# A change to a kernel

A Trainium2 kernel in raw Bass. Each change is traced through the code before it is run; then its result is given, and at the end why.

## The inputs

From the reference program:

~~~python
kernel_name = 'mk_macaron_d1_jaxref_r8_d97eaf'
_drawn_inputs = setup_inputs
def setup_inputs(seed: int=0):
    np.random.seed(seed)
    _w = jnp.asarray
    def _L0_attn_setup():
        import jax, jax.numpy as jnp
        import numpy as np
        HIDDEN = 128
        TILE = 128
        key = jax.random.key(seed)
        ks = jax.random.split(key, 9)
        B, S, D = (2, 512, HIDDEN)
        s = 1.0 / np.sqrt(D)
        return {'batch': jax.random.normal(ks[0], (B, S, D), jnp.float32), 'Wq': jax.random.normal(ks[1], (D, D), jnp.float32) * s, 'bq': jax.random.normal(ks[2], (D,), jnp.float32) * 0.01, 'Wk': jax.random.normal(ks[3], (D, D), jnp.float32) * s, 'bk': jax.random.normal(ks[4], (D,), jnp.float32) * 0.01, 'Wv': jax.random.normal(ks[5], (D, D), jnp.float32) * s, 'bv': jax.random.normal(ks[6], (D,), jnp.float32) * 0.01, 'Wo': jax.random.normal(ks[7], (D, D), jnp.float32) * s, 'bo': jax.random.normal(ks[8], (D,), jnp.float32) * 0.01}
    _L0_attn_in = _L0_attn_setup()
    def _L0_ffn_setup():
        import jax, jax.numpy as jnp
        import numpy as np
        TOP_K = 2
        E = 8
        D = 128
        F = 256
        B, S = (2, 128)
        key = jax.random.key(seed)
        ks = jax.random.split(key, 8)
        sc = 0.02
        return {'x_bsD': jax.random.normal(ks[0], (B, S, D), dtype=jnp.float32), 'router_DE': jax.random.normal(ks[1], (D, E), dtype=jnp.float32) * sc, 'w_in_shared_FD': jax.random.normal(ks[2], (F, D), dtype=jnp.float32) * sc, 'w_out_shared_DF': jax.random.normal(ks[3], (D, F), dtype=jnp.float32) * sc, 'w_swiglu_FD': jax.random.normal(ks[4], (F, D), dtype=jnp.float32) * sc, 'w_in_eDF': jax.random.normal(ks[5], (E, D, F), dtype=jnp.float32) * sc, 'w_swiglu_eDF': jax.random.normal(ks[6], (E, D, F), dtype=jnp.float32) * sc, 'w_out_eFD': jax.random.normal(ks[7], (E, F, D), dtype=jnp.float32) * sc}
    _L0_ffn_in = _L0_ffn_setup()
    _d = {'L0_attn_batch': _L0_attn_in['batch'], 'L0_attn_Wq': _L0_attn_in['Wq'], 'L0_attn_bq': _L0_attn_in['bq'], 'L0_attn_Wk': _L0_attn_in['Wk'], 'L0_attn_bk': _L0_attn_in['bk'], 'L0_attn_Wv': _L0_attn_in['Wv'], 'L0_attn_bv': _L0_attn_in['bv'], 'L0_attn_Wo': _L0_attn_in['Wo'], 'L0_attn_bo': _L0_attn_in['bo'], 'L0_ffn_router_DE': _L0_ffn_in['router_DE'], 'L0_ffn_w_in_shared_FD': _L0_ffn_in['w_in_shared_FD'], 'L0_ffn_w_out_shared_DF': _L0_ffn_in['w_out_shared_DF'], 'L0_ffn_w_swiglu_FD': _L0_ffn_in['w_swiglu_FD'], 'L0_ffn_w_in_eDF': _L0_ffn_in['w_in_eDF'], 'L0_ffn_w_swiglu_eDF': _L0_ffn_in['w_swiglu_eDF'], 'L0_ffn_w_out_eFD': _L0_ffn_in['w_out_eFD']}
    _x0 = _d['L0_attn_batch']
    _d['L0_attn_batch'] = jax.random.normal(jax.random.fold_in(jax.random.key(seed), 1), (16, 512, 128), dtype=_x0.dtype)
    del _x0
    return _d
def setup_inputs(seed=0):
    import zlib
    import numpy as np
    out = dict(_drawn_inputs(seed))
    spreads = {}
    factors = {'L0_attn_bq': 8.0,
     'L0_attn_bk': 8.0,
     'L0_attn_bv': 5.242,
     'L0_attn_bo': 5.433,
     'L0_ffn_router_DE': 8.0,
     'L0_ffn_w_in_shared_FD': 6.836,
     'L0_ffn_w_out_shared_DF': 6.76,
     'L0_ffn_w_swiglu_FD': 6.826,
     'L0_ffn_w_in_eDF': 8.0,
     'L0_ffn_w_swiglu_eDF': 8.0,
     'L0_ffn_w_out_eFD': 8.0}
    for name, (base, spread) in spreads.items():
        noise = np.random.default_rng([zlib.crc32(name.encode()), seed]).standard_normal(out[name].shape)
        drawn = base * np.exp(spread * noise) if base else spread * noise
        out[name] = jnp.asarray(drawn.astype(out[name].dtype))
    for name, factor in factors.items():
        out[name] = (out[name] * factor).astype(out[name].dtype)
    return out
~~~

## The kernel

This version passes the check below. Parts that the changes do not touch are left out, as marked.

~~~python
from contextlib import ExitStack
import concourse.bass as bass
from concourse import mybir
F32 = mybir.dt.float32
F32R = mybir.dt.float32r
BF16 = mybir.dt.bfloat16
I32 = mybir.dt.int32
U32 = mybir.dt.uint32
ACT = mybir.ActivationFunctionType
ALU = mybir.AluOpType
AXX = mybir.AxisListType.X
P = 128
BT = 4
TOPK = 2
# ... lines 15 to 17 left out
    def __init__(self, eng, sem, n=0):
        self.eng, self.sem, self.n = eng, sem, n
    def did(self, ins):
        ins.then_inc(self.sem, 1)
        self.n += 1
        return ins
    def mark(self):
        return self.sem, self.n
    def settle(self):
        self.eng.wait_ge(self.sem, self.n)
def macaron(nc, batch, wq, bq, wk, bk, wv, bv, wo, bo, router, w_in_sh, w_out_sh, w_sw_sh,
            w_in_e, w_sw_e, w_out_e, out):
    B, S, D = batch.shape
    E, _, F = w_in_e.shape
    N = B * S
    T = N // P
    NB = T // BT
    W = BT * P
# ... lines 36 to 38 left out
    CAP = N + 2 * P
    SLOTS = 8
    XB = 10
    NT = TOPK * T // 2 + E - 1
# ... lines 43 to 51 stand in the diff
    ROW = D + 2
    PADS = TOPK * N
    SCALE = float(D) ** -0.5
    SENT = BT * TOPK * 16
    RB = 4
# ... lines 57 to 63 stand in the diff
    FIRST_OF = {lo: g for g, (lo, hi) in enumerate(GROUPS)}
    x_t = batch.rearrange("b (j p) d -> p (b j) d", p=P)
    out_t = out.rearrange("b (j p) d -> p (b j) d", p=P)
    pairs = nc.dram_tensor("pairs", [E * CAP + DUMMY * 2 * P, ROW], F32).ap()
    results = nc.dram_tensor("results", [PADS + (E + DUMMY) * 2 * P, D], F32).ap()
    results_t = results[0:PADS, :].rearrange("(k t p) d -> p k t d", k=TOPK, p=P)
    with ExitStack() as ctx:
        def sb(name, shape, dt=F32, mem=ctx):
            return mem.enter_context(nc.sbuf_tensor(name, shape, dt))
        def sem(name):
            return ctx.enter_context(nc.semaphore(name))
# ... lines 75 to 77 left out
        X = sb("X", [P, T, D])
# ... lines 79 to 89 left out
        ident = sb("ident", [P, P])
        before = sb("before", [P, P], BF16)
# ... lines 92 to 98 stand in the diff
        eps_c = sb("eps_c", [P, 1])
# ... lines 100 to 120 stand in the diff
        TNH = sb("TNH", [P, 2, BT, TOPK])
        HOT = sb("HOT", [P, BT, TOPK, E])
# ... lines 123 to 139 left out
        y_loaded = sems("y_loaded", 2)
        yf_loaded = sems("yf_loaded", YBUFS)
# ... lines 142 to 144 left out
        y_sent = sems("y_sent", XB)
        stored = sems("stored", 2)
# ... lines 147 to 153 left out
        def x_block(b):
            return X[:, BT * b:BT * b + BT, :]
# ... lines 156 to 159 left out
        block = ctx.enter_context(nc.Block())
# ... lines 161 to 181 left out
        def dve_top(dve, st, n):
# ... lines 183 to 185 left out
            for j in range(BT):
                ins = dve.max(TOP[:, n % 2, j, :], SC[:, j, :])
            ins.then_inc(k["topped"], 1)
        def dve_pick(dve, st, n):
            dve.wait_ge(k["topped"], n + 1)
            for j in range(BT):
                ins = dve.max_index(TOPI[:, j, :], TOP[:, n % 2, j, :], SC[:, j, :])
# ... lines 193 to 201 left out
            st.did(dve.tensor_tensor(CUMB[:, :, :], HOTB[:, 1:BT + 1, :], HOTB[:, 0:BT, :], ALU.add))
            st.settle()
            dve.tensor_tensor(CUMB[:, 2:BT, :], CUMB[:, 2:BT, :], CUMB[:, 0:BT - 2, :], ALU.add).then_inc(k["picked"], 1)
# ... lines 205 to 213 stand in the diff
            st.settle()
            with nc.allow_low_precision(reason="row numbers: whole, below 2^24"):
                dve.tensor_reduce(POS[:, buf, :, :], PICK[:, :, :, :], AXX, ALU.add).then_inc(k["placed"], 1)
        def pool_scatter(pool, n, buf, pay, sent):
# ... lines 218 to 220 left out
            for j in range(BT):
                for c in range(TOPK):
                    pool.indirect_dma_start(pairs, bass.IndirectOffsetOnAxis(ap=POS[:, buf, j, c:c + 1], axis=0),
# ... lines 224 to 285 stand in the diff
            st.did(dve.tensor_tensor(packed[:, :, :], to[0:1, 3 * P:3 * P + NTAB].rearrange("a (r u) -> a r u", u=SLOTS),
                                     places[:, :].unsqueeze(1).to_broadcast([1, NW, SLOTS]), ALU.mult))
            st.did(dve.tensor_copy(row_of[:, :], to[0:1, 2 * P:2 * P + NTAB]))
# ... lines 289 to 297 stand in the diff
            pads = [sp.alloc_register(f"pad{ffn}_{e}") for e in range(E)]
            sp.reg_load(pads, pad_at[0:1, :])
# ... lines 300 to 302 left out
            sp.wait_ge(k["padded"], 16 * E * (ffn + 1))
        with ExitStack() as mem:
            PAY = sb("PAY1", [P, RB, TOPK, BT, ROW], mem=mem)
# ... lines 306 to 319 left out
            ST = sb("ST1", [P, T, 6], mem=mem)
            MV = sb("MV1", [P, T, 2], mem=mem)
# ... lines 322 to 324 left out
            def _(sp):
                for g in range(2):
                    lo, hi = GROUPS[g]
                    sp.dma_start(X[:, BT * lo:BT * hi, :], x_t[:, BT * lo:BT * hi, :]).then_inc(x_loaded[g], 16)
                small = k["small_loaded"]
                sp.dma_start(wst[:, 0:2, :], w_in_sh.rearrange("(c p) d -> p c d", p=P)).then_inc(small, 16)
                sp.dma_start(wst[:, 2:4, :], w_sw_sh.rearrange("(c p) d -> p c d", p=P)).then_inc(small, 16)
                sp.dma_start(wst[:, 4:6, :].rearrange("p c d -> p (c d)"), w_out_sh).then_inc(small, 16)
                for n, w in enumerate((wq, wk, wv, wo)):
                    sp.dma_start(wqo[:, n, :], w).then_inc(small, 16)
                for g in range(2, len(GROUPS)):
                    lo, hi = GROUPS[g]
                    sp.dma_start(X[:, BT * lo:BT * hi, :], x_t[:, BT * lo:BT * hi, :]).then_inc(x_loaded[g], 16)
                sp.wait_ge(k["consts"], 1)
                sp.dma_start(pairs[E * CAP:E * CAP + DUMMY * 2 * P, :].rearrange("(e p) r -> p e r", p=P),
                             pad_rows[:, :, :]).then_inc(k["pads_written"], 16)
                st3 = stage[:, :].rearrange("p (e g f) -> p e g f", e=E, g=2)
                sp.dma_start(st3[:, :, 0, :], w_in_e.rearrange("e d f -> d e f")).then_inc(k["weights_loaded"], 16)
                sp.dma_start(st3[:, :, 1, :], w_sw_e.rearrange("e d f -> d e f")).then_inc(k["weights_loaded"], 16)
                sp.dma_start(WOE[:, :].rearrange("p (e c d) -> p e c d", e=E, c=FC),
                             w_out_e.rearrange("e (c p) d -> p e c d", p=P)).then_inc(k["weights_loaded"], 16)
                sp.wait_ge(k["weights_loaded"], 48)
                sp_pad(sp, 0)
            @block.gpsimd
            def _(pool):
                st = Steps(pool, pool_s)
                for m, v in ((ident, 0.0), (before, 1.0), (ones, 1.0), (HOTB, 0.0), (eps_c, EPS)):
                    ins = pool.memset(m[tuple(slice(None) for _ in m.shape)], v)
# ... lines 353 to 356 left out
                st.did(pool.affine_select(out=ident[:, :], in_=ident[:, :], compare_op=ALU.not_equal, fill=1.0,
                                          base=0, pattern=[[-1, P]], channel_multiplier=1))
                st.did(pool.affine_select(out=before[:, :], in_=before[:, :], compare_op=ALU.is_gt, fill=0.0,
                                          base=0, pattern=[[1, P]], channel_multiplier=-1))
                st.did(pool.iota(ints[:, E:2 * E], pattern=[[1, E]], base=0, channel_multiplier=0))
                st.did(pool.iota(ints[:, 0:E], pattern=[[CAP, E]], base=0, channel_multiplier=0))
                st.did(pool.iota(dest[:, :, :], pattern=[[N, TOPK], [P, T]], base=0, channel_multiplier=1))
# ... lines 364 to 370 stand in the diff
                st.did(pool.iota(ints[:, :], pattern=[[P, 2 * E]], base=PADS + 2 * E * P, channel_multiplier=1))
# ... lines 372 to 388 stand in the diff
                    if j == 0:
                        pool.wait_ge(k["normed"], b + 1)
                    pool.tensor_copy(PAY[:, b % RB, 1, j, 0:D], PAY[:, b % RB, 0, j, 0:D]).then_inc(k["pay1"], 1)
                def scatter(n, c):
                    b, j = n // BT, n % BT
                    if j == 0 and c == 0:
                        pool.wait_ge(k["gated"], b + 1)
                        pool.wait_ge(k["placed"], b + 1)
                    if c == 1:
                        pool.wait_ge(k["pay1"], n + 1)
                    pool.indirect_dma_start(
                        pairs, bass.IndirectOffsetOnAxis(ap=POS[:, b % RB, j, c:c + 1], axis=0),
                        PAY[:, b % RB, c, j, :], None).then_inc(scattered1[b % RB], 16)
# ... lines 402 to 466 left out
            def _(dve):
# ... lines 468 to 556 left out
                for i in range(-2, NB + 3):
# ... lines 558 to 573 left out
                    if 0 <= i + 1 < NB:
                        low(i + 1)
                        gate(i + 1)
# ... lines 577 to 583 stand in the diff
                        shared_weights()
# ... lines 585 to 595 left out
            def _(pe):
# ... lines 597 to 701 left out
        def dve_shared_step(dve, i, lo, hi, KH, KL, SSG, HID):
            if lo <= i + 2 < hi:
                b = i + 2
                dve.wait_ge(k["xt_high"], NB - WOVEN + b + 1)
                dve.tensor_tensor(KL[:, b % 2, :], XTR[:, W * b:W * (b + 1)], KH[:, b % 2, :].bitcast(F32),
                                  ALU.subtract).then_inc(k["kept_split"], 1)
            if lo <= i + 1 < hi:
                b = i + 1
                for c in range(FC):
                    dve.wait_ge(k[f"silu{c}"], NB - WOVEN + b + 1)
                    dve.tensor_tensor(HID[:, b % 2, c * W:(c + 1) * W], bank[3 + 2 * c][:, :], SSG[:, c, :], ALU.mult)\
# ... lines 713 to 721 stand in the diff
                mem = ctx if ffn else own
                XS = sb(f"XS{ffn}", [P, XB, 2, ROW], mem=mem)
# ... lines 724 to 730 left out
                halves = 2 * WOVEN if ffn else 0
# ... lines 732 to 734 left out
                tile_at, half_at = [], []
# ... lines 736 to 744 left out
                def half_of(n):
                    return EARLY + half_at.index(n) // 2, half_at.index(n) % 2
# ... lines 747 to 757 stand in the diff
                    return (done + i) // XB
                class Numbers:
# ... lines 760 to 769 left out
                    def ahead(self, i):
# ... lines 771 to 773 left out
                    def expert(self, i):
                        return self.eng.snap(self.numbers[i % 4], min_val=0, max_val=E - 1)
                @block.vector
                def _(dve):
# ... lines 778 to 790 left out
                    def low(n):
                        dve.wait_ge(k["xs_high"], past + n + 1)
                        x = half_x(n) if is_half(n) else bank[tile_at[n] % 2][:, 0:2 * P]
                        dve.tensor_tensor(XSL[:, n % 2, :], x, XSH[:, n % 2, :].bitcast(F32),
                                          ALU.subtract).then_inc(k["xs_low"], 1)
# ... lines 796 to 801 stand in the diff
                           .then_inc(k["half_added"], 1)
                    no.ahead(0)
                    dve.wait_ge(xs_loaded[slot(0)], 16 * (turns(0) + 1))
                    weights(0)
# ... lines 806 to 815 stand in the diff
                            low(i + 2)
# ... lines 817 to 824 left out
                def _(pool):
                    for i in range(NT):
                        u = slot(i)
                        pool.wait_ge(k["e_out"], done + i + 1)
                        for j in range(2):
# ... lines 830 to 840 stand in the diff
                    sp.wait_ge(k["table_done"], ffn + 1)
                    for r in range(NW):
                        sp.reg_load(rows, row_of[0:1, r * SLOTS:(r + 1) * SLOTS])
                        if r == 0:
                            sp.wait_ge(k["shared_added"], NB + EARLY if ffn else NB)
                            sent = scattered2 if ffn else scattered1
                            for n, s in enumerate(sent):
                                sp.wait_ge(s, SENT * len(range(n, NB, len(sent))))
                        for u in range(min(SLOTS, NT - r * SLOTS)):
                            row = sp.snap(rows[u], min_val=0, max_val=E * CAP + (DUMMY - 1) * 2 * P)
                            i = r * SLOTS + u
                            if turns(i):
# ... lines 853 to 870 stand in the diff
                        if j == 0:
                            act.wait_ge(xs_loaded[slot(i)], 16 * (turns(i) + 1))
                        act.activation(XG[:, i % 2, j, :], XS[:, slot(i), j, 0:D], ACT.Copy,
                                       scale=XS[:, slot(i), j, AT_GATE:AT_GATE + 1]).then_inc(k["xs_scaled"], 1)
                    def high(n):
                        if is_half(n):
                            b, h = half_of(n)
                            act.wait_ge(k["xt_copied"], NB * ffn + b + 1)
# ... lines 879 to 958 left out
                            down(i - 1)
# ... lines 960 to 988 stand in the diff
            PAY = sb("PAY2", [P, AB, TOPK, BT, ROW], mem=mem)
            KH = sb("KHa", [P, EARLY, W], F32R, mem=mem)
            KL = sb("KLa", [P, EARLY, W], F32R, mem=mem)
            AN = sb("AN", [P, 2, BT, D], mem=mem)
# ... lines 993 to 996 left out
            PR = sb("PR", [P, 2, BT, W], mem=mem)
# ... lines 998 to 1004 left out
            LA = sb("LA", [P, BT], mem=mem)
            RA = sb("RA", [P, 4, BT], mem=mem)
            NA = sb("NA", [P, 4, BT], mem=mem)
            SR = sb("SR", [P, BT, 6], mem=mem)
            MR = sb("MR", [P, 4, BT, 2], mem=mem)
# ... lines 1010 to 1014 left out
            HID = Y2[:, :, :, :, :].rearrange("p b c j d -> p b (c j d)")
            @block.sync
# ... lines 1017 to 1024 stand in the diff
                def second(b, h):
                    half = slice(h * BT // 2, (h + 1) * BT // 2)
                    if h == 0:
                        pool.wait_ge(k["normed"], NB + b + 1)
                        pool.tensor_copy(PAY[:, b % AB, :, :, AT_DEST:AT_DEST + 1].bitcast(I32),
                                         dest[:, :, BT * b:BT * b + BT].unsqueeze(3))
                    pool.tensor_copy(PAY[:, b % AB, 1, half, 0:D], PAY[:, b % AB, 0, half, 0:D])\
                        .then_inc(k["pay2"], 1)
                def scatter(b, j):
                    if j == 0:
                        pool.wait_ge(k["gated"], NB + b + 1)
                        pool.wait_ge(k["placed"], NB + b + 1)
                    if j % 2 == 0:
                        pool.wait_ge(k["pay2"], 2 * b + j // 2 + 1)
# ... lines 1039 to 1065 stand in the diff
                    dve.tensor_reduce(NM[:, b % 2, a, :], bank[4 + a % 2][:, :].rearrange("p (g c) -> p g c", c=P),
                                      AXX, ALU.max, negate=True).then_inc(m_ready[a], 1)
# ... lines 1068 to 1127 left out
                def early_product(b, c):
                    dve.wait_ge(k[f"silu{c}"], NB + b + 1)
                    dve.tensor_tensor(HID[:, b % 2, c * W:(c + 1) * W], bank[EARLY_BANKS[c][1]][:, :], SSG[:, c, :],
                                      ALU.mult).then_inc(k[f"hid{c}"], 1)
                def early_add(b):
                    dve.wait_ge(k["down"], NB + b + 1)
                    dve.scalar_tensor_tensor(out=x_block(b), in0=bank[7][:, :].rearrange("p (j d) -> p j d", d=D),
# ... lines 1135 to 1142 stand in the diff
                    if 0 <= i < NB:
                        maximum(i, 1)
# ... lines 1145 to 1167 left out
                        early_low(1)
                        early_low(2)
# ... lines 1170 to 1176 stand in the diff
                early_add(0)
                early_product(2, 0)
# ... lines 1179 to 1181 left out
                vec_at[0] = st.n
            @block.scalar
# ... lines 1184 to 1191 stand in the diff
                    act.activation(RA[:, b % 4, :], LA[:, :], ACT.Exp, scale=-0.5).then_inc(k["a_rstd"], 1)
                def normalise(b):
# ... lines 1194 to 1196 left out
                    for j in range(BT):
                        ins = act.activation(AN[:, b % 2, j, :], X[:, BT * b + j, :], ACT.Identity,
                                             bias=NA[:, b % 4, j:j + 1], scale=RA[:, b % 4, j:j + 1])
# ... lines 1200 to 1441 left out
                early_down(1)
                early_down(2)
# ... lines 1444 to 1468 stand in the diff
        with ExitStack() as mem:
            SSG = sb("SSGf", [P, FC, W], mem=mem)
            HID = sb("HIDf", [P, 2, FC * W], mem=mem)
            @block.sync
# ... lines 1473 to 1489 stand in the diff
            @block.scalar
            def _(act):
# ... lines 1492 to 1502 stand in the diff
        "L0_ffn_w_swiglu_FD", "L0_ffn_w_in_eDF", "L0_ffn_w_swiglu_eDF", "L0_ffn_w_out_eFD"]
def kernel(**inputs):
# ... lines 1505 to 1518 left out
~~~

## The check

Each version is built for the chip and then run in the instruction-level simulator with its race detector on. The run must end, and the outputs must be finite and agree with the reference within bounds. A version can fail by a data race, a semaphore race, a deadlock, NaN or inf, wrong values, a read of memory that it has not written, or a refusal by the build. The simulator fills memory that was never written with NaN and refuses most reads of bytes that still belong to an earlier tile.

## Change 1, to the kernel above

~~~diff
--- before.py
+++ after.py
@@ -43,9 +43,8 @@
     NW = -(-NT // SLOTS)
     NTAB = NW * SLOTS
     DUMMY = 8
-    LV = N // (2 * P)
-    PER = 2 * E
-    AHEAD = 4
+    FIRST = E - 1 + TOPK * W // (2 * P)
+    PER = TOPK * W // (2 * P)
     assert NTAB <= P
     assert NTAB - TOPK * T // 2 <= DUMMY
     AT_DEST, AT_GATE = D, D + 1
@@ -57,7 +56,7 @@
     AB = 3
     YBUFS = 4
     EARLY = 3
-    WOVEN = 6
+    WOVEN = 8
     LATE = EARLY + WOVEN
     GROUPS = [(0, 1), (1, 4), (4, 8), (8, 12), (12, 16)]
     LAST_OF = {hi - 1: g for g, (lo, hi) in enumerate(GROUPS)}
@@ -92,7 +91,7 @@
         ones = sb("ones", [P, P], BF16)
         expert_no = sb("expert_no", [P, E])
         region = sb("region", [P, E])
-        next_row = sb("next_row", [P, E])
+        row_after = sb("row_after", [P, NB + 1, E])
         dest = sb("dest", [P, TOPK, T], I32)
         pad_rows = sb("pad_rows", [P, 2 * E, ROW])
         pad_at = sb("pad_at", [1, E], I32)
@@ -100,21 +99,22 @@
         ints = sb("ints", [P, E * 2], I32)
         places = sb("places", [1, SLOTS])
         upto = sb("upto", [P, E, E])
-        lev_no = sb("lev_no", [P, LV])
+        block_no = sb("block_no", [P, NB])
         place_no = sb("place_no", [P, 2])
-        no_one = sb("no_one", [P, 2, E])
-        ints_t = sb("ints_t", [P, LV + 2], I32)
+        ints_t = sb("ints_t", [P, NB + 2], I32)
         packed = sb("packed", [1, NW, SLOTS])
         row_of = sb("row_of", [1, NTAB], I32)
         words_f = sb("words_f", [1, NW])
         words_of = sb("words_of", [1, NW], I32)
-        tcnt = sb("tcnt", [P, 4, E])
-        tcnt_i = sb("tcnt_i", [P, 2, E], I32)
+        tfl = sb("tfl", [P, NB, E])
+        tin = sb("tin", [P, 2, NB, E], I32)
+        opened = sb("opened", [P, NB + 1, E])
+        by_expert = sb("by_expert", [P, 2, E, NB])
+        of_block = sb("of_block", [P, 4, NB])
+        of_expert = sb("of_expert", [P, 5, E])
         tee = sb("tee", [P, E, E])
-        least = sb("least", [P, LV, E])
-        lev_of = sb("lev_of", [P, 3, LV])
-        one_of = sb("one_of", [P, 6])
-        found = sb("found", [P, 3])
+        one_of = sb("one_of", [P, 8])
+        found = sb("found", [P, 2])
         SC = sb("SC", [P, BT, E])
         TOP = sb("TOP", [P, 2, BT, 8])
         TOPI = sb("TOPI", [P, BT, 8], U32)
@@ -205,9 +205,9 @@
         def dve_place(dve, st, n, buf, ranks):
             dve.wait_ge(k["ranked"], n + 1)
             st.did(dve.tensor_tensor(RANK[:, :, :], ranks[:, 64:64 + BT * E].rearrange("p (j e) -> p j e", e=E),
-                                     next_row[:, :].unsqueeze(1).to_broadcast([P, BT, E]), ALU.add))
-            st.settle()
-            dve.tensor_tensor(next_row[:, :], ranks[:, 64 + BT * E:64 + (BT + 1) * E], next_row[:, :], ALU.add)\
+                                     row_after[:, n % NB, :].unsqueeze(1).to_broadcast([P, BT, E]), ALU.add))
+            st.settle()
+            dve.tensor_tensor(row_after[:, n % NB + 1, :], ranks[:, 64 + BT * E:64 + (BT + 1) * E], row_after[:, n % NB, :], ALU.add)\
                 .then_inc(k["rank_taken"], 1)
             st.did(dve.tensor_tensor(PICK[:, :, :, :], HOT[:, :, :, :],
                                      RANK[:, :, :].unsqueeze(2).to_broadcast([P, BT, TOPK, E]), ALU.mult))
@@ -224,62 +224,66 @@
                                             pay[:, c, j, :], None).then_inc(sent, 16)
         def dve_table_ends(dve, st, ffn):
             dve.wait_ge(k["rank_taken"], NB * (ffn + 1))
-            dve.tensor_copy(pad_at[:, :], next_row[0:1, :]).then_inc(k["pads_known"], 1)
-            st.did(dve.tensor_tensor(tcnt[:, 0, :], next_row[:, :], region[:, :], ALU.subtract))
-            st.settle()
-            st.did(dve.tensor_scalar(tcnt_i[:, 0, :], tcnt[:, 0, :], float(2 * P - 1), None, ALU.add))
-            st.settle()
-            st.did(dve.tensor_scalar(tcnt_i[:, 1, :], tcnt_i[:, 0, :], 8, None, ALU.arith_shift_right))
-            st.settle()
-            st.did(dve.tensor_copy(tcnt[:, 1, :], tcnt_i[:, 1, :]))
-            st.settle()
-        def dve_table_levels(dve, st):
-            tiles = tcnt[:, 1, :]
-            total, level, base, which, spare, over = (one_of[:, n:n + 1] for n in range(6))
-            below, here, kept = lev_of[:, 0, :], lev_of[:, 1, :], lev_of[:, 2, :]
-            st.did(dve.tensor_tensor(least[:, :, :], tiles.unsqueeze(1).to_broadcast([P, LV, E]),
-                                     lev_no[:, :].unsqueeze(2).to_broadcast([P, LV, E]), ALU.min))
-            st.did(dve.tensor_reduce(total, tiles, AXX, ALU.add))
-            st.settle()
-            st.did(dve.tensor_reduce(below, least[:, :, :], AXX, ALU.add))
-            st.settle()
-            st.did(dve.tensor_tensor(here, place_no[:, 0:1].to_broadcast([P, LV]), below, ALU.is_ge))
-            st.did(dve.tensor_tensor(over, place_no[:, 0:1], total, ALU.subtract))
-            st.settle()
-            st.did(dve.tensor_reduce(level, here, AXX, ALU.add))
-            st.did(dve.tensor_tensor(kept, here, below, ALU.mult))
-            st.settle()
+            dve.tensor_copy(pad_at[:, :], row_after[0:1, NB, :]).then_inc(k["pads_known"], 1)
+            st.did(dve.tensor_tensor(tfl[:, :, :], row_after[:, 1:NB + 1, :],
+                                     region[:, :].unsqueeze(1).to_broadcast([P, NB, E]), ALU.subtract))
+            st.settle()
+            st.did(dve.tensor_scalar(tin[:, 0, :, :], tfl[:, :, :], float(2 * P - 1), None, ALU.add))
+            st.settle()
+            st.did(dve.tensor_scalar(tin[:, 1, :, :], tin[:, 0, :, :], 8, None, ALU.arith_shift_right))
+            st.settle()
+            st.did(dve.tensor_copy(opened[:, 1:NB + 1, :], tin[:, 1, :, :]))
+            st.settle()
+        def dve_table_starts(dve, st):
+            start, base, which, expert, past_it, tile, seen, at = (one_of[:, n:n + 1] for n in range(8))
+            upto_b, here, kept, this = (of_block[:, n, :] for n in range(4))
+            fresh, held, count, under, mine = (of_expert[:, n, :] for n in range(5))
+            st.did(dve.tensor_reduce(upto_b, opened[:, 1:NB + 1, :], AXX, ALU.add))
+            st.did(dve.tensor_tensor(tfl[:, :, :], opened[:, 1:NB + 1, :], opened[:, 0:NB, :], ALU.subtract))
+            st.settle()
+            st.did(dve.tensor_tensor(here, place_no[:, 0:1].to_broadcast([P, NB]), upto_b, ALU.is_ge))
+            st.settle()
+            st.did(dve.tensor_reduce(start, here, AXX, ALU.add))
+            st.did(dve.tensor_tensor(kept, here, upto_b, ALU.mult))
+            st.settle()
+            st.did(dve.tensor_tensor(this, block_no[:, :], start.to_broadcast([P, NB]), ALU.is_equal))
             st.did(dve.tensor_reduce(base, kept, AXX, ALU.max))
-            st.did(dve.tensor_tensor(tcnt[:, 2, :], tiles, level.to_broadcast([P, E]), ALU.is_ge))
-            st.settle()
+            st.settle()
+            st.did(dve.tensor_tensor(by_expert[:, 0, :, :], tfl[:, :, :].rearrange("p b e -> p e b"),
+                                     this.unsqueeze(1).to_broadcast([P, E, NB]), ALU.mult))
+            st.did(dve.tensor_tensor(by_expert[:, 1, :, :], opened[:, 0:NB, :].rearrange("p b e -> p e b"),
+                                     this.unsqueeze(1).to_broadcast([P, E, NB]), ALU.mult))
             st.did(dve.tensor_tensor(which, place_no[:, 1:2], base, ALU.subtract))
-            st.did(dve.tensor_tensor(tee[:, :, :], upto[:, :, :], tcnt[:, 2, :].unsqueeze(1).to_broadcast([P, E, E]), ALU.mult))
-            st.settle()
-            st.did(dve.tensor_reduce(tcnt[:, 3, :], tee[:, :, :], AXX, ALU.add))
-            st.settle()
-            st.did(dve.tensor_tensor(tcnt[:, 3, :], tcnt[:, 3, :], which.to_broadcast([P, E]), ALU.is_equal))
-            st.settle()
-            st.did(dve.tensor_tensor(tcnt[:, 2, :], tcnt[:, 2, :], tcnt[:, 3, :], ALU.mult))
-            st.settle()
-            st.did(dve.tensor_tensor(tee[:, 0:2, :], tcnt[:, 2, :].unsqueeze(1).to_broadcast([P, 2, E]), no_one[:, :, :], ALU.mult))
-            st.settle()
-            st.did(dve.tensor_reduce(found[:, 0:2], tee[:, 0:2, :], AXX, ALU.add))
-            st.settle()
-            expert, known = found[:, 0:1], found[:, 1:2]
-            st.did(dve.tensor_scalar(spare, known, -1.0, 1.0, ALU.mult, ALU.add))
-            st.did(dve.scalar_tensor_tensor(out=level, in0=level, scalar=-1.0, in1=known, op0=ALU.add, op1=ALU.mult))
-            st.settle()
-            st.did(dve.tensor_tensor(over, over, spare, ALU.mult))
-            st.did(dve.scalar_tensor_tensor(out=which, in0=spare, scalar=float(E), in1=expert, op0=ALU.mult, op1=ALU.add))
-            st.settle()
-            st.did(dve.tensor_tensor(level, level, over, ALU.add))
-            st.did(dve.tensor_scalar(which, which, float(CAP), None, ALU.mult))
-            st.settle()
-            dve.scalar_tensor_tensor(out=found[:, 2:3], in0=level, scalar=float(2 * P), in1=which,
+            st.settle()
+            st.did(dve.tensor_reduce(fresh, by_expert[:, 0, :, :], AXX, ALU.add))
+            st.did(dve.tensor_reduce(held, by_expert[:, 1, :, :], AXX, ALU.add))
+            st.settle()
+            st.did(dve.tensor_tensor(tee[:, :, :], upto[:, :, :], fresh.unsqueeze(1).to_broadcast([P, E, E]), ALU.mult))
+            st.settle()
+            st.did(dve.tensor_reduce(count, tee[:, :, :], AXX, ALU.add))
+            st.settle()
+            st.did(dve.tensor_tensor(under, which.to_broadcast([P, E]), count, ALU.is_gt))
+            st.settle()
+            st.did(dve.tensor_reduce(expert, under, AXX, ALU.add))
+            st.did(dve.tensor_tensor(count, count, under, ALU.mult))
+            st.settle()
+            st.did(dve.tensor_reduce(past_it, count, AXX, ALU.max))
+            st.did(dve.tensor_tensor(mine, expert_no[:, :], expert.to_broadcast([P, E]), ALU.is_equal))
+            st.settle()
+            st.did(dve.tensor_tensor(mine, mine, held, ALU.mult))
+            st.did(dve.tensor_tensor(which, which, past_it, ALU.subtract))
+            st.did(dve.tensor_scalar(at, expert, float(CAP), None, ALU.mult))
+            st.did(dve.tensor_scalar(found[:, 0:1], expert, float(E - 1), None, ALU.min))
+            st.settle()
+            st.did(dve.tensor_reduce(seen, mine, AXX, ALU.add))
+            st.settle()
+            st.did(dve.scalar_tensor_tensor(out=tile, in0=which, scalar=-1.0, in1=seen, op0=ALU.add, op1=ALU.add))
+            st.settle()
+            dve.scalar_tensor_tensor(out=found[:, 1:2], in0=tile, scalar=float(2 * P), in1=at,
                                      op0=ALU.mult, op1=ALU.add).then_inc(k["tabled"], 1)
         def pe_table(pe, ffn, to):
             pe.wait_ge(k["tabled"], ffn + 1)
-            pe.transpose(to[0:1, 2 * P:3 * P], found[:, 2:3], ident[:, :])
+            pe.transpose(to[0:1, 2 * P:3 * P], found[:, 1:2], ident[:, :])
             pe.transpose(to[0:1, 3 * P:4 * P], found[:, 0:1], ident[:, :]).then_inc(k["table_turned"], 1)
         def dve_table_rows(dve, st, ffn, to):
             dve.wait_ge(k["table_turned"], ffn + 1)
@@ -289,9 +293,7 @@
             st.settle()
             st.did(dve.tensor_reduce(words_f[:, :], packed[:, :, :], AXX, ALU.add))
             st.settle()
-            st.did(dve.tensor_copy(words_of[:, :], words_f[:, :]))
-            st.settle()
-            dve.tensor_copy(next_row[:, :], region[:, :]).then_inc(k["table_done"], 1)
+            dve.tensor_copy(words_of[:, :], words_f[:, :]).then_inc(k["table_done"], 1)
         def sp_pad(sp, ffn):
             sp.wait_ge(k["pads_known"], ffn + 1)
             sp.wait_ge(k["consts"], 2)
@@ -364,7 +366,7 @@
                 st.settle()
                 st.did(pool.tensor_copy(expert_no[:, :], ints[:, E:2 * E]))
                 st.did(pool.tensor_copy(region[:, :], ints[:, 0:E]))
-                st.did(pool.tensor_copy(next_row[:, :], ints[:, 0:E]))
+                st.did(pool.tensor_copy(row_after[:, 0, :], ints[:, 0:E]))
                 st.settle()
                 pool.memset(pad_rows[:, :, :], 0.0).then_inc(k["prep_done"], 1)
                 pool.wait_ge(k["prep_done"], 2)
@@ -372,17 +374,16 @@
                 st.settle()
                 pool.tensor_copy(pad_rows[:, :, D:D + 1].bitcast(I32), ints[:, :].unsqueeze(2)).then_inc(k["consts"], 1)
                 st.did(pool.memset(upto[:, :, :], 1.0))
-                st.did(pool.iota(ints_t[:, 0:LV], pattern=[[1, LV]], base=0, channel_multiplier=0))
-                st.did(pool.iota(ints_t[:, LV:LV + 2], pattern=[[1, 2]], base=0, channel_multiplier=1))
-                st.did(pool.memset(no_one[:, 1, :], 1.0))
-                st.did(pool.tensor_copy(no_one[:, 0, :], expert_no[:, :]))
+                st.did(pool.iota(ints_t[:, 0:NB], pattern=[[1, NB]], base=0, channel_multiplier=0))
+                st.did(pool.iota(ints_t[:, NB:NB + 2], pattern=[[1, 2]], base=0, channel_multiplier=1))
+                st.did(pool.memset(opened[:, 0, :], 0.0))
                 for u in range(SLOTS):
                     st.did(pool.memset(places[:, u:u + 1], float(E ** u)))
                 st.settle()
                 st.did(pool.affine_select(out=upto[:, :, :], in_=upto[:, :, :], compare_op=ALU.is_ge, fill=0.0,
                                           base=0, pattern=[[1, E], [-1, E]], channel_multiplier=0))
-                st.did(pool.tensor_copy(lev_no[:, :], ints_t[:, 0:LV]))
-                st.did(pool.tensor_copy(place_no[:, :], ints_t[:, LV:LV + 2]))
+                st.did(pool.tensor_copy(block_no[:, :], ints_t[:, 0:NB]))
+                st.did(pool.tensor_copy(place_no[:, :], ints_t[:, NB:NB + 2]))
                 pool.wait_ge(pool_s, st.n)
                 def second(n):
                     b, j = n // BT, n % BT
@@ -577,7 +578,7 @@
                         dve_place(dve, st, i + 1, (i + 1) % RB, bank[7])
                         if i + 1 == NB - 1:
                             dve_table_ends(dve, st, 0)
-                            dve_table_levels(dve, st)
+                            dve_table_starts(dve, st)
                     if i == NB - 1:
                         dve_table_rows(dve, st, 0, bank[7])
                     if i == -1:
@@ -713,9 +714,15 @@
                        .then_inc(k[f"hid{c}"], 1)
             if lo <= i < hi:
                 dve.wait_ge(k["down"], NB - WOVEN + i + 1)
+                dve.wait_ge(k["combined"], i + 1)
                 dve.scalar_tensor_tensor(out=x_block(i), in0=bank[6][:, :].rearrange("p (j d) -> p j d", d=D),
                                          scalar=0.5, in1=x_block(i), op0=ALU.mult, op1=ALU.add)\
                    .then_inc(k["shared_added"], 1)
+        def store_place(b):
+            done = PER * b + FIRST + 16
+            if b < EARLY:
+                return done
+            return max(done, -(-2 * (b - EARLY + 1) * NT // (2 * WOVEN + 1)) + XB + 6)
         def experts(ffn):
             done = NT * ffn
             with ExitStack() as own:
@@ -747,11 +754,17 @@
                 def half_x(n):
                     b, h = half_of(n)
                     return XTR[:, W * b + 2 * P * h:W * b + 2 * P * (h + 1)]
-                arrived = {PER * (b + 1) - 1 + XB: b for b in range(AHEAD)}
-                summed_at = {PER * (b + 1) + 4: b for b in range(AHEAD)}
-                used_at = {PER * (b + 1) + 12: b for b in range(AHEAD - 1)}
-                stored_at = {PER * (b + 2) + XB + 6: b for b in range(2)}
-                assert max(summed_at) < NT and max(used_at) < NT and PER * AHEAD <= NT
+                def quarters_at(i):
+                    return [(b, i - (PER * b + FIRST - 1 + XB)) for b in range(NB - 1)
+                            if 0 <= i - (PER * b + FIRST - 1 + XB) < 4]
+                summed_at = {PER * b + FIRST + 6: b for b in range(NB)}
+                joined_at = {PER * b + FIRST + 7: b for b in range(NB)}
+                halved_at = {PER * b + FIRST + 8 + h: (b, h) for b in range(NB) for h in range(2)}
+                stored_at = {store_place(b): b for b in range(LATE)}
+                assert PER * (NB - 1) + FIRST == NT
+                def joins_first(b, n):
+                    t = PER * b + FIRST + 7
+                    return t < NT and tile_at.index(t) <= n + 1
                 def slot(i):
                     return (done + i) % XB
                 def turns(i):
@@ -796,6 +809,8 @@
                     def half_add(n):
                         b, h = half_of(n)
                         dve.wait_ge(k["e_down"], past + n + 1)
+                        if joins_first(b, n):
+                            dve.wait_ge(k["combined"], b + 1)
                         half = X[:, BT * b + 2 * h:BT * b + 2 * h + 2, :]
                         dve.scalar_tensor_tensor(out=half, in0=bank[6 + n % 2][:, 0:2 * D].rearrange("p (j d) -> p j d", d=D),
                                                  scalar=0.5, in1=half, op0=ALU.mult, op1=ALU.add)\
@@ -806,10 +821,18 @@
                     for i in range(-2, ALL):
                         if 0 <= i:
                             product(i)
-                            if tile_at[i] in used_at and ffn:
-                                dve_results(dve, used_at[tile_at[i]])
-                            elif tile_at[i] in used_at:
-                                dve_moments(dve, st, used_at[tile_at[i]])
+                            t = tile_at[i]
+                            if ffn and t in summed_at:
+                                dve_sum(dve, summed_at[t])
+                            elif ffn and t in joined_at:
+                                b = joined_at[t]
+                                dve_results(dve, b, sum(half_of(n)[0] <= b for n in half_at if n + 1 < i))
+                            elif t in summed_at:
+                                total(dve, summed_at[t])
+                            elif t in joined_at:
+                                added(dve, joined_at[t])
+                            if not ffn and t in halved_at and halved_at[t][0] < IN_FIRST:
+                                dve_moments(dve, st, *halved_at[t])
                         if i + 3 < ALL and not is_half(i + 3):
                             no.ahead(tile_at[i + 3])
                         if i + 2 < ALL:
@@ -830,11 +853,6 @@
                             pool.indirect_dma_start(
                                 results, bass.IndirectOffsetOnAxis(ap=XS[:, u, j, AT_DEST:AT_DEST + 1].bitcast(U32), axis=0),
                                 YO[:, u, j, :], None).then_inc(y_sent[u], 16)
-                        if i in summed_at and ffn:
-                            pool_sum(pool, summed_at[i])
-                        elif i in summed_at:
-                            pool_total(pool, summed_at[i])
-                            pool_added(pool, summed_at[i])
                 @block.sync
                 def _(sp):
                     rows = [sp.alloc_register(f"row{ffn}_{i}") for i in range(SLOTS)]
@@ -853,18 +871,18 @@
                                 sp.wait_ge(y_sent[slot(i)], 32 * turns(i))
                             sp.dma_start(XS[:, slot(i), :, :], pairs[ds(row, 2 * P), :].rearrange("(j p) r -> p j r", p=P))\
                                 .then_inc(xs_loaded[slot(i)], 16)
-                            if i in arrived and ffn:
-                                sp_results(sp, arrived[i])
-                            elif i in arrived:
-                                sp_rows(sp, arrived[i])
-                            if i in stored_at and ffn:
+                            for b, q in quarters_at(i):
+                                (sp_results if ffn else sp_rows)(sp, b, q)
+                            if ffn and i in stored_at:
                                 sp_store(sp, stored_at[i])
-                    for i in range(NT - XB, PER * AHEAD):
-                        sp.wait_ge(y_sent[slot(i)], 32 * (turns(i) + 1))
-                    if ffn:
-                        sp_results(sp, AHEAD - 1)
-                    else:
-                        sp_rows(sp, AHEAD - 1)
+                    for i in range(NT, NT + XB):
+                        sp.wait_ge(y_sent[slot(i - XB)], 32 * (turns(i - XB) + 1))
+                        for b, q in quarters_at(i):
+                            (sp_results if ffn else sp_rows)(sp, b, q)
+                        if ffn and i in stored_at:
+                            sp_store(sp, stored_at[i])
+                    for q in range(4):
+                        (sp_results if ffn else sp_rows)(sp, NB - 1, q)
                 @block.scalar
                 def _(act):
                     def scale(i, j):
@@ -960,29 +978,30 @@
         front = ctx.enter_context(ExitStack())
         Y2 = sb("Y2", [P, 2, TOPK, BT, D], mem=front)
         SA = sb("SA", [P, BT, 6], mem=front)
-        MA = sb("MA", [P, 4, BT, 2], mem=front)
-        def sp_rows(sp, b):
-            if b >= 2:
+        MA = sb("MA", [P, NB, BT, 2], mem=front)
+        IN_FIRST = (NT - FIRST - 10) // PER + 1
+        def sp_rows(sp, b, q):
+            if q == 0 and b >= 2:
                 sp.wait_ge(k["a_added"], b - 1)
-            for c in range(TOPK):
-                sp.dma_start(Y2[:, b % 2, c, :, :], results_t[:, c, BT * b:BT * b + BT, :])\
-                    .then_inc(y_loaded[b % 2], 16)
-        def pool_total(pool, b):
-            pool.wait_ge(y_loaded[b % 2], 32 * (b // 2 + 1))
-            pool.tensor_tensor(Y2[:, b % 2, 0, :, :], Y2[:, b % 2, 0, :, :], Y2[:, b % 2, 1, :, :], ALU.add)\
+            c, at = q // 2, q % 2 * BT // 2
+            sp.dma_start(Y2[:, b % 2, c, at:at + BT // 2, :],
+                         results_t[:, c, BT * b + at:BT * b + at + BT // 2, :]).then_inc(y_loaded[b % 2], 16)
+        def total(eng, b):
+            eng.wait_ge(y_loaded[b % 2], 64 * (b // 2 + 1))
+            eng.tensor_tensor(Y2[:, b % 2, 0, :, :], Y2[:, b % 2, 0, :, :], Y2[:, b % 2, 1, :, :], ALU.add)\
                 .then_inc(k["summed"], 1)
-        def pool_added(pool, b):
-            pool.wait_ge(k["summed"], b + 1)
-            pool.tensor_tensor(x_block(b), x_block(b), Y2[:, b % 2, 0, :, :], ALU.add)\
+        def added(eng, b):
+            eng.wait_ge(k["summed"], b + 1)
+            eng.tensor_tensor(x_block(b), x_block(b), Y2[:, b % 2, 0, :, :], ALU.add)\
                 .then_inc(k["a_added"], 1)
-        def dve_moments(dve, st, b):
+        def dve_moments(dve, st, b, h):
             dve.wait_ge(k["a_added"], b + 1)
-            for j in range(BT):
+            for j in range(h * BT // 2, (h + 1) * BT // 2):
                 ins = dve.bn_stats(SA[:, j, :], x_tile(b, j).rearrange("p a d -> p (a d)"))
             st.did(ins)
             st.settle()
-            for j in range(BT):
-                ins = dve.bn_aggr(MA[:, b % 4, j, :], SA[:, j, :])
+            for j in range(h * BT // 2, (h + 1) * BT // 2):
+                ins = dve.bn_aggr(MA[:, b, j, :], SA[:, j, :])
             ins.then_inc(k["a_stats"], 1)
         experts(0)
         with front, ExitStack() as mem:
@@ -1017,8 +1036,6 @@
             def _(sp):
                 for u, s in enumerate(y_sent):
                     sp.wait_ge(s, 32 * len(range(u, NT, XB)))
-                for b in range(AHEAD, NB):
-                    sp_rows(sp, b)
                 sp_pad(sp, 1)
             @block.gpsimd
             def _(pool):
@@ -1039,27 +1056,20 @@
                     for c in range(TOPK):
                         pool.indirect_dma_start(pairs, bass.IndirectOffsetOnAxis(ap=POS[:, b % AB, j, c:c + 1], axis=0),
                                                 PAY[:, b % AB, c, j, :], None).then_inc(scattered2[b % AB], 16)
-                for i in range(AHEAD - 8, NB):
-                    if 0 <= i < NB:
-                        second(i, 0)
-                        scatter(i, 0)
-                    if 0 <= i + 8 < NB:
-                        pool_total(pool, i + 8)
-                    if 0 <= i < NB:
-                        scatter(i, 1)
-                        second(i, 1)
-                        scatter(i, 2)
-                    if 0 <= i + 8 < NB:
-                        pool_added(pool, i + 8)
-                    if 0 <= i < NB:
-                        scatter(i, 3)
+                for i in range(NB):
+                    second(i, 0)
+                    scatter(i, 0)
+                    scatter(i, 1)
+                    second(i, 1)
+                    scatter(i, 2)
+                    scatter(i, 3)
             @block.vector
             def _(dve):
                 st = Steps(dve, vec, vec_at[0])
                 dve.wait_ge(k["table_done"], 1)
                 def shift(b):
                     dve.wait_ge(k["a_rstd"], b + 1)
-                    dve.scalar_tensor_tensor(out=NA[:, b % 4, :], in0=MA[:, b % 4, :, 0], scalar=-1.0, in1=RA[:, b % 4, :],
+                    dve.scalar_tensor_tensor(out=NA[:, b % 4, :], in0=MA[:, b, :, 0], scalar=-1.0, in1=RA[:, b % 4, :],
                                              op0=ALU.mult, op1=ALU.mult).then_inc(k["a_shift"], 1)
                 def maximum(b, a):
                     dve.wait_ge(s_made[a], b + 1)
@@ -1135,8 +1145,15 @@
                                              scalar=0.5, in1=x_block(b), op0=ALU.mult, op1=ALU.add)\
                        .then_inc(k["shared_added"], 1)
                 for i in range(-3, NB + 3):
-                    if AHEAD - 1 <= i + 3 < NB:
-                        dve_moments(dve, st, i + 3)
+                    if i == 0:
+                        for b in range(NB):
+                            if PER * b + FIRST + 6 >= NT:
+                                total(dve, b)
+                            if PER * b + FIRST + 7 >= NT:
+                                added(dve, b)
+                    if IN_FIRST <= i + 3 < NB:
+                        dve_moments(dve, st, i + 3, 0)
+                        dve_moments(dve, st, i + 3, 1)
                     if 0 <= i - 1 < NB:
                         weigh(i - 1)
                         scale(i - 1, 0)
@@ -1170,7 +1187,7 @@
                 dve_table_ends(dve, st, 1)
                 early_product(0, 0)
                 early_product(0, 1)
-                dve_table_levels(dve, st)
+                dve_table_starts(dve, st)
                 early_product(1, 0)
                 early_product(1, 1)
                 dve_table_rows(dve, st, 1, bank[1])
@@ -1184,8 +1201,8 @@
             def _(act):
                 act.preload_act_table_set("natural_log_exp_and_others")
                 def deviation_a(b):
-                    act.wait_ge(k["a_stats"], b + 1)
-                    act.activation(LA[:, :], MA[:, b % 4, :, 1], ACT.Ln, bias=eps_c[:, :]).then_inc(k["a_log"], 1)
+                    act.wait_ge(k["a_stats"], 2 * (b + 1))
+                    act.activation(LA[:, :], MA[:, b, :, 1], ACT.Ln, bias=eps_c[:, :]).then_inc(k["a_log"], 1)
                     if b >= 4:
                         act.wait_ge(k["a_normed"], b - 3)
                     act.wait_ge(k["a_log"], b + 1)
@@ -1444,25 +1461,27 @@
         KH = sb("KHf", [P, 2, W], F32R)
         KL = sb("KLf", [P, 2, W], F32R)
         YF = sb("YF", [P, YBUFS, TOPK, BT, D])
-        def sp_results(sp, b):
-            if b >= YBUFS:
+        def sp_results(sp, b, q):
+            if q == 0 and b >= YBUFS:
                 sp.wait_ge(k["combined"], b - YBUFS + 1)
-            for c in range(TOPK):
-                sp.dma_start(YF[:, b % YBUFS, c, :, :], results_t[:, c, BT * b:BT * b + BT, :])\
-                    .then_inc(yf_loaded[b % YBUFS], 16)
+            c, at = q // 2, q % 2 * BT // 2
+            sp.dma_start(YF[:, b % YBUFS, c, at:at + BT // 2, :],
+                         results_t[:, c, BT * b + at:BT * b + at + BT // 2, :]).then_inc(yf_loaded[b % YBUFS], 16)
         def sp_store(sp, b):
             sp.wait_ge(k["combined"], b + 1)
-            sp.dma_start(out_t[:, BT * b:BT * (b + 1), :], x_block(b)).then_inc(stored[(b + 1) % 2], 16)
-        def pool_sum(pool, b):
-            pool.wait_ge(yf_loaded[b % YBUFS], 32 * (b // YBUFS + 1))
-            pool.tensor_tensor(YF[:, b % YBUFS, 0, :, :], YF[:, b % YBUFS, 0, :, :], YF[:, b % YBUFS, 1, :, :],
-                               ALU.add).then_inc(k["summed"], 1)
-        def dve_results(dve, b):
+            if b >= LATE:
+                sp.wait_ge(k["shared_added"], NB - WOVEN + b + 1)
+            elif b >= EARLY:
+                sp.wait_ge(k["half_added"], 2 * (b - EARLY + 1))
+            sp.dma_start(out_t[:, BT * b:BT * (b + 1), :], x_block(b)).then_inc(stored[b % 2], 16)
+        def dve_sum(dve, b):
+            dve.wait_ge(yf_loaded[b % YBUFS], 64 * (b // YBUFS + 1))
+            dve.tensor_tensor(YF[:, b % YBUFS, 0, :, :], YF[:, b % YBUFS, 0, :, :], YF[:, b % YBUFS, 1, :, :],
+                              ALU.add).then_inc(k["summed"], 1)
+        def dve_results(dve, b, halves):
             dve.wait_ge(k["summed"], NB + b + 1)
-            if b >= LATE:
-                dve.wait_ge(k["shared_added"], NB - WOVEN + b + 1)
-            elif b >= EARLY:
-                dve.wait_ge(k["half_added"], 2 * (b - EARLY + 1))
+            if EARLY <= b < LATE and halves > 2 * (b - EARLY):
+                dve.wait_ge(k["half_added"], halves)
             dve.tensor_tensor(x_block(b), x_block(b), YF[:, b % YBUFS, 0, :, :], ALU.add)\
                .then_inc(k["combined"], 1)
         experts(1)
@@ -1473,17 +1492,11 @@
             def _(sp):
                 for u, s in enumerate(y_sent):
                     sp.wait_ge(s, 32 * len(range(u, 2 * NT, XB)))
-                for b in range(AHEAD, NB + 3):
-                    if b < NB:
-                        sp_results(sp, b)
-                    if b >= 5:
-                        sp_store(sp, b - 3)
+                for b in range(NB):
+                    if b >= LATE or store_place(b) >= NT + XB:
+                        sp_store(sp, b)
                 for s in stored:
                     sp.wait_ge(s, 16 * NB // 2)
-            @block.gpsimd
-            def _(pool):
-                for b in range(AHEAD, NB):
-                    pool_sum(pool, b)
             @block.tensor
             def _(pe):
                 pe_shared(pe, LATE, NB, KH, KL, HID)
@@ -1492,11 +1505,12 @@
                 act_shared(act, LATE, NB, KH, SSG)
             @block.vector
             def _(dve):
-                ahead = AHEAD - 1
+                ahead = (NT - FIRST - 8) // PER + 1
                 for i in range(LATE - 1, NB):
                     dve_shared_step(dve, i, LATE, NB, KH, KL, SSG, HID)
-                    while ahead < NB and (ahead < LATE or ahead <= i) and (ahead < AHEAD + 2 * (i - LATE) or i == NB - 1):
-                        dve_results(dve, ahead)
+                    if ahead < NB and i >= LATE + 1:
+                        dve_sum(dve, ahead)
+                        dve_results(dve, ahead, 2 * WOVEN)
                         ahead += 1
 _INS = ["L0_attn_batch", "L0_attn_Wq", "L0_attn_bq", "L0_attn_Wk", "L0_attn_bk", "L0_attn_Wv", "L0_attn_bv",
         "L0_attn_Wo", "L0_attn_bo", "L0_ffn_router_DE", "L0_ffn_w_in_shared_FD", "L0_ffn_w_out_shared_DF",
~~~

### Trace

1. Hunks in order.
   - Constants: `FIRST` is new, `PER` is redefined, `AHEAD` and `LV` go, and `WOVEN` becomes 8.
   - Buffers: `row_after` replaces `next_row`, and new table scratch replaces the level scratch.
   - `dve_place`, `dve_table_ends`, `dve_table_starts`, `pe_table`, `dve_table_rows`: tiles are ordered by starting block.
   - Pool setup: `block_no`, `opened[:, 0]`, `row_after[:, 0]`.
   - `dve_shared_step` gains a wait on `combined`; `store_place` is new.
   - `experts`: quarter loads of results, sums on Vector, and moments in halves.
   - `sp_rows`, `total`, `added`, `dve_moments`; `MA` has 16 slots.
   - Attention: Pool adds are removed, Vector does blocks 14 and 15, and `a_stats` counts by two.
   - Final part: `sp_results`, `sp_store`, `dve_sum`, `dve_results` and the tail loops.

2. Numbers: N=8192, T=64, NB=16, W=512, NT=64+7=71, PER=4, FIRST=7+4=11. The assert `PER * (NB - 1) + FIRST == NT` gives 60+11=71 and holds. NW=9, NTAB=72, and 72-64=8 meets DUMMY. LATE=3+8=11.

3. Is `row_after` ever read unwritten? Pool writes slot 0 before `prep_done`, at the place where it wrote `next_row`. `dve_place` reads slot `n % NB` and writes slot `n % NB + 1`. At n=16 it reads slot 0 again, still the region starts, so the removed reset is not needed. `dve_table_ends` waits `rank_taken` at 16 or 32 and reads slots 1 to 16, all written.

4. Table values.
   - `opened[b+1,e]` is ceil(count/256). For place p, `start` counts blocks whose total is at most p, `base` is the last such total, and `which` is p+1-base.
   - `upto` keeps e' at most e, so `count` is an inclusive sum. `under` is `which > count`, and its sum is the expert. `tile` is which-1-past_it+held, the right index within the expert.
   - Dummy place: start=16, `this` all zero, fresh and held zero, expert 8, at 8*CAP, tile p-total. The largest used is 70-64=6, below DUMMY, and `found[:, 0:1]` is clamped to 7.
   - Values stay below 2^24.

5. Are the table's same-engine reads settled? `base` is settled before `which`. `count` is multiplied in place beside a reduce of `under`, and both only read `under`. `which` is reduced by `past_it` after a settle, and `tile` follows another. `opened[:, 0, :]` is set by Pool before its `wait_ge(pool_s, st.n)`, beside `place_no`, so it has the same protection. The last writer in `dve_table_rows` now increments `table_done`, and `row_of` was settled earlier.

6. Can block b be loaded before its results exist? Tiles begun through block b are at most 4(b+1)+7=4b+11, indices up to 4b+10. Quarter 0 is issued at step 4b+20, after `y_sent` of tile 4b+10. The tail waits tiles 61 to 70 at steps 71 to 80, block 14 loads at 76 to 79, and block 15 loads after 80. Every block is covered by full DMA completion counts.

7. Buffer reuse: `sp_rows` for b waits `a_added` b-1, meaning `added(b-2)`. That runs at tile 4b+10, while the SP queue stands at step 4b+20. `yf_loaded` and `y_loaded` rise by 4*16=64 per block, matching the waits. With reuse gated by `combined` or `a_added`, one semaphore never mixes two blocks in flight.

8. Does Vector deadlock by taking the sums? At tile 4b+17 it needs SP step 4b+23, which needs tile 4b+13 sent. Vector's product for 4b+13 is four tiles back. SP has already loaded well past tile 4b+17. No visible wait leads from that tile's output back to the sum.

9. Edges: summed 4b+17 and joined 4b+18 are below 71 through b=13. Attention at i=0 handles 14 and 15, each total before its add. IN_FIRST is 50//4+1=13, so halves at 4b+19 and 4b+20 cover b up to 12 (68), and attention takes 13 to 15. `a_stats` gains two per block, and `deviation_a` waits `2 * (b + 1)`. The schedule keys fall in different residues mod 4, so none collide.

10. Pool lost its waits in attention. Those waits also delayed writes to `PAY2`, which lies in memory freed by the first experts. Is that now unordered with result scatters? `second` waits `normed` NB+b+1. Vector at i=0 now waits for block 15's load, issued after every `y_sent` wait, before `maximum(0, 1)` in the same iteration. Thus the first normalised block follows it. `HID` over `Y2` is written by `early_product`, after the adds, whose `a_added` count Vector itself waits for in `dve_moments`.

11. `x_block` in the second experts: `dve_results` and `half_add` both modify X. A half issued after the join waits `combined`, and a join after some halves waits `half_added`. The test `tile_at.index(t) <= n + 1` matches the count `n + 1 < i`, provided that `half_add(n)` falls in trip n+1. That call is left out. If it does, either order is waited for and gives the same sum, up to rounding.

12. Stores: `store_place` for 0 to 10 gives 27, 31, 35, 39, 43, 47, 51, 58, 67, 75, 83, all distinct. Block 10 at 83 is beyond 81 and goes to the final loop with 11 to 15. Each parity gets 8 stores, matching 128. Store 7 at step 58 needs `combined` at tile 46 and ten halves, near tile 42 if evenly spaced; no cycle appears.

13. Late loop: ahead = 52//4+1=14. At i=12 block 14 is joined, at i=13 block 15. Steps 14 and 15 then wait `combined` 15 and 16, already issued. `shared_added` at i=11 is 16-8+12=20, following 16+3.

14. Space: the table scratch grows from 1996 to 4240 bytes, and `MA` by 384, so 2628 bytes per partition in all. The full total cannot be formed. New operands are SBUF fp32 or int32 with ordinary strides, and no GPSIMD operand is in PSUM.

15. Weighing: no fault was found. The riskiest new access is the early read of `results` while later scatters run. It is closed by `sp.wait_ge(y_sent[slot(i)], 32 * turns(i))` together with the tile bound 4b+11. Residual risk is the unseen weave placement and the space total. The forecast is a pass.

Verdict before the run: it passes the check (chance of passing: 79 in 100).

### Result

The version passed the check. It also gave the right result on a Trainium2 chip.

## Why change 1 passed

A near version failed with a semaphore race:

~~~text
SemaphoreRace: Pool (I-8964) increments semaphore 157:a_added from 14 to 15 and is not ordered after SP (I-5260)'s wait for it >= 14, which can be met by DVE (I-4101) (incremented it to 14) and also by this update: on hardware the wait may pass after either.
~~~

From that version to this one:

~~~diff
--- before.py
+++ after.py
@@ -1057,9 +1057,4 @@
                         pool.indirect_dma_start(pairs, bass.IndirectOffsetOnAxis(ap=POS[:, b % AB, j, c:c + 1], axis=0),
                                                 PAY[:, b % AB, c, j, :], None).then_inc(scattered2[b % AB], 16)
-                for b in range(NB):
-                    if PER * b + FIRST + 6 >= NT:
-                        total(pool, b)
-                    if PER * b + FIRST + 7 >= NT:
-                        added(pool, b)
                 for i in range(NB):
                     second(i, 0)
@@ -1151,4 +1146,10 @@
                        .then_inc(k["shared_added"], 1)
                 for i in range(-3, NB + 3):
+                    if i == 0:
+                        for b in range(NB):
+                            if PER * b + FIRST + 6 >= NT:
+                                total(dve, b)
+                            if PER * b + FIRST + 7 >= NT:
+                                added(dve, b)
                     if IN_FIRST <= i + 3 < NB:
                         dve_moments(dve, st, i + 3, 0)
~~~

The place most easily broken is the reuse of `Y2`. For block 15, `sp_rows` executes `sp.wait_ge(k["a_added"], b - 1)`, a wait for 14, and then loads slot 1, which held block 13. The count must mean that blocks 0 to 13 are added.

In this version every `added` is issued on Vector: blocks 0 to 13 in `experts(0)`, then 14 and 15 through `added(dve, b)`. The fourteenth increment is therefore block 13's.

The near version ran blocks 14 and 15 through `total(pool, b)` and `added(pool, b)`. Block 14 sits in the other slot, and its load is issued before the wait for 14. Pool's add waited on `summed` at 15, but by the message its increment of `a_added` was not ordered after SP's wait, nor, since it could meet that wait too, after Vector's increment to 14, so that wait could pass on Vector's update or on Pool's. Had Pool's update come before Vector's for block 13, SP could have loaded over block 13's sum while it was still needed; that order was not run. Moving both calls into Vector's loop at `if i == 0:` leaves one ordered incrementer.

The deciding rule comes from the message: a wait must not be one that can be met by one update and also by another from an engine that nothing orders with it. That ScalarE, VectorE and GpSimdE queues are strict FIFO comes from the Trainium skill's PSUM page.

The trace in hindsight. The forecast was right. Step 7 came nearest: it reads `a_added` at b-1 as "meaning `added(b-2)`" but never says that this needs all increments on one engine or otherwise ordered. Step 10 places the adds of blocks 14 and 15 on Vector without tying them to that count. The final step names the read of `results` as riskiest, not this reuse. Step 11 rested on the left-out call of `half_add`, and steps 8 and 12 on unseen parts of the weave. The pass settles that the build finds room and that the run ends without a reported race; the chip run also gave right values.

To carry over. When additions that increment one counting semaphore are moved between engines, check each wait that gates a buffer's reuse: unless the wait takes every increment that can have landed, the count names a particular block only while every increment comes from one in-order queue or is otherwise ordered.
